# A change to a kernel

A Trainium2 kernel in Tile. Each change is traced through the code before it is run; then its result is given, and at the end why.

## The inputs

From the reference program:

~~~python
kernel_name = 'mk_adj_seq_d4_adj_128_81ed70'
~~~

The reference program's inputs, by name, type and shape:

~~~text
x: float32 [16, 1024, 128]
adj: int32 [1024, 1024]
L0_gnn_Wq: float32 [128, 128]
L0_gnn_Wk: float32 [128, 128]
L0_gnn_Wv: float32 [128, 128]
L0_gnn_Wo: float32 [128, 128]
L0_gnn_bo: float32 [128]
L0_gnn_ln1_g: float32 [128]
L0_gnn_ln1_b: float32 [128]
L0_gnn_W1: float32 [128, 256]
L0_gnn_b1: float32 [256]
L0_gnn_W2: float32 [256, 128]
L0_gnn_b2: float32 [128]
L0_gnn_ln2_g: float32 [128]
L0_gnn_ln2_b: float32 [128]
L1_gnn_W: float32 [128, 128]
L1_gnn_a_src: float32 [128]
L1_gnn_a_dst: float32 [128]
L1_gnn_ln_gamma: float32 [128]
L1_gnn_ln_beta: float32 [128]
L2_gnn_Wq: float32 [128, 128]
L2_gnn_Wk: float32 [128, 128]
L2_gnn_Wv: float32 [128, 128]
L2_gnn_Wo: float32 [128, 128]
L2_gnn_bo: float32 [128]
L2_gnn_ln1_g: float32 [128]
L2_gnn_ln1_b: float32 [128]
L2_gnn_W1: float32 [128, 256]
L2_gnn_b1: float32 [256]
L2_gnn_W2: float32 [256, 128]
L2_gnn_b2: float32 [128]
L2_gnn_ln2_g: float32 [128]
L2_gnn_ln2_b: float32 [128]
L3_gnn_Wq: float32 [128, 128]
L3_gnn_Wk: float32 [128, 128]
L3_gnn_Wv: float32 [128, 128]
L3_gnn_Wo: float32 [128, 128]
L3_gnn_bo: float32 [128]
L3_gnn_ln1_g: float32 [128]
L3_gnn_ln1_b: float32 [128]
L3_gnn_W1: float32 [128, 256]
L3_gnn_b1: float32 [256]
L3_gnn_W2: float32 [256, 128]
L3_gnn_b2: float32 [128]
L3_gnn_ln2_g: float32 [128]
L3_gnn_ln2_b: float32 [128]
~~~

## The kernel

This version passes the check below. Parts that the changes do not touch are left out, as marked.

~~~python
from contextlib import ExitStack
from itertools import islice
import numpy as np
import concourse.bacc as bacc
import concourse.bass as bass
import concourse.tile as tile
from concourse import mybir
from concourse._compat import with_exitstack
from concourse.hw_specs import get_activation_tables
from concourse.bass_utils import run_bass_kernel_spmd
from concourse.masks import make_identity
F32 = mybir.dt.float32
BF16 = mybir.dt.bfloat16
I32 = mybir.dt.int32
AF = mybir.ActivationFunctionType
ALU = mybir.AluOpType
PSUM = bass.MemoryType.PSUM
DRAM = bass.MemoryType.DRAM
P = 128
D = 128
H = 8
HD = 16
FF = 256
F = FF // P
EPS = 1e-5
SLOPE = 0.2
NEG = -(2.0**100)
FLOOR = -(2.0**99)
TINY = 1e-30
ATTN = ("Wq", "Wk", "Wv", "Wo", "bo", "ln1_g", "ln1_b", "W1", "b1", "W2", "b2", "ln2_g", "ln2_b")
GAT = ("W", "a_src", "a_dst", "ln_gamma", "ln_beta")
LAYERS = (("L0", ATTN), ("L1", GAT), ("L2", ATTN), ("L3", ATTN))
B = 16
N = 1024
T = N // P
GR = 2
G = B // GR
HF = 2
GH = G // HF
ROW = G * D
S = 4
J = P // 32
ROWS = (
# ... lines 44 to 48 left out
CAPS = (
# ... lines 50 to 52 left out
TOP = max(map(max, CAPS))
QUADS = TOP // S
MIX = J
def row_of(t, j):
    return ROWS[j][t]
SORTED_CAPS = [0] * (T * J)
MOVES = [0] * (T * J)
# ... lines 60 to 63 left out
COUNT = [[c // S for c in _caps] for _caps in CAPS]
QUARTERS = []
for _t in range(T):
    _q = [(_j, _s) for _j in range(J) for _s in range(S * COUNT[_t][_j], CAPS[_t][_j])]
    _first = _q[0][0]
    QUARTERS.append(_q + [(_first, S * COUNT[_t][_first] + _s) for _s in range(len(_q), S)])
assert all(len(_q) == S for _q in QUARTERS)
SHARED = [sorted({j for j, _ in _q}) for _q in QUARTERS]
PIECES = []
for _t in range(T):
    _c = [(_j, _r) for _r in range(QUADS) for _j in (0, 2, 1, 3) if COUNT[_t][_j] > _r]
    PIECES.append([sorted(_c[_k : _k + 2]) for _k in range(0, len(_c), 2)])
    PIECES[_t].insert(3, [(MIX, 0)])
PLACE = {
    (_t, *_c): _n for _t in range(T) for _n, _c in enumerate(sum(PIECES[_t], []))
}
MOST = max(sum(map(len, _pieces)) for _pieces in PIECES)
MARK = {}
for _t in range(T):
    for _j in range(J):
        for _r in range(COUNT[_t][_j]):
            MARK[_t, _j, _r] = len(MARK)
    for _j in SHARED[_t]:
        MARK[_t, MIX, _j] = len(MARK)
def of_piece(v, piece):
    a, b = piece[0][0], piece[-1][0]
    if len(piece) == 2 and a == b:
        return v[:, a : a + 1].to_broadcast([v.shape[0], 2, v.shape[2]])
    return v[:, a : b + 1 : max(b - a, 1)]
STEPS = 13
GRAPH_STEPS = 7
LATE = (1, 1, 2, 2)
EDGES = 4
AHEAD = 4
LIMIT = 1e25
BOTH = list(get_activation_tables("gen3")).index("natural_log_exp_and_others")
def rows_of(v, n=P):
    return bass.AP(tensor=v.tensor, offset=v.offset, ap=[[0, n], [1, v.shape[0]]])
@with_exitstack
def sparse_path(ctx: ExitStack, tc: tile.TileContext, a: dict, out: bass.AP, flag):
    nc = tc.nc
    const = ctx.enter_context(tc.tile_pool(name="const", bufs=1))
    dram = ctx.enter_context(tc.tile_pool(name="dram", bufs=1, space=DRAM))
    banks = ctx.enter_context(tc.tile_pool(name="banks", bufs=4, space=PSUM))
    ybanks = ctx.enter_context(tc.tile_pool(name="ybanks", bufs=2, space=PSUM))
    accs = ctx.enter_context(tc.tile_pool(name="accs", bufs=1, space=PSUM))
    def bank(shape):
        return banks.tile(shape, F32, tag="ps", name="ps")
    ident = const.tile([P, P], F32, name="ident")
    make_identity(nc, ident)
    centre = const.tile([P, P], F32, name="centre")
    nc.vector.tensor_scalar(centre, ident, 1.0 / D, None, ALU.subtract)
    rep = const.tile([P, J, S, 32], F32, name="rep")
# ... lines 117 to 122 left out
    def rep_of(j, whole=False):
        q = slice(0, P) if whole else slice(32 * j, 32 * j + 32)
        return rep[q, j].rearrange("p s n -> p (s n)")
# ... lines 126 to 131 left out
    root = const.tile([P, 1], F32, name="root")
    nc.vector.memset(root, (EPS / D) ** 0.5)
    idx = const.tile([P, 2, T, J, QUADS], I32, name="idx")
    marks = const.tile([P, len(MARK), 32], F32, name="marks")
    nc.gpsimd.memset(marks, 0.0)
    places = const.tile([P, GR, T], I32, name="places")
    halves = const.tile([P, HF], I32, name="halves")
    bad = const.tile([P, T], F32, name="bad")
    seen = const.tile([P, 2, G * H], F32, name="seen")
    nc.gpsimd.memset(seen, 0.0)
    wts = ctx.enter_context(tc.tile_pool(name="wts", bufs=2))
    states = ctx.enter_context(tc.tile_pool(name="states", bufs=2))
    inputs = ctx.enter_context(tc.tile_pool(name="inputs", bufs=4))
    gathers = ctx.enter_context(tc.tile_pool(name="gathers", bufs=EDGES))
    reps = ctx.enter_context(tc.tile_pool(name="reps", bufs=2))
    ones_ = ctx.enter_context(tc.tile_pool(name="ones_", bufs=1))
    twos = ctx.enter_context(tc.tile_pool(name="twos", bufs=2))
    exps = ctx.enter_context(tc.tile_pool(name="exps", bufs=2))
    scratch = ctx.enter_context(ExitStack())
    s1 = scratch.enter_context(tc.tile_pool(name="s1", bufs=1))
    s3 = scratch.enter_context(tc.tile_pool(name="s3", bufs=3))
    def gather_buffer():
        return gathers.tile([P, max(4 * ROW, J * (ROW + G))], F32, tag="e", name="e")
    little = const.tile([P, T * TOP + 32 + 4 * J * QUADS], F32, name="little")
    at = [0]
    def some(*shape, dtype=F32):
        n = at[0]
        at[0] += int(np.prod(shape))
        t = little[:, n : at[0]]
        t = t if dtype == F32 else t.bitcast(dtype)
        return t.rearrange("p (j k) -> p j k", k=shape[-1])
# ... lines 163 to 165 left out
    def fetch_edges(fetch):
        edges = s3.tile([P, N], I32, tag="edges", name="edges")
        fetch(edges)
        return edges
    def graph(wide):
        def by_columns(t):
            return fetch_edges(
                lambda e: nc.sync.dma_start(e, a["adj"][t * P : (t + 1) * P, :])
            )
# ... lines 175 to 182 left out
        cols_i = s1.tile([P, 2, T], I32, name="cols_i")
# ... lines 184 to 188 left out
        caps = s1.tile([P, T + T * J], F32, name="caps")
        cols = s1.tile([P, 2, T], F32, name="cols")
        nid = s1.tile([P, T], F32, name="nid")
        three = s1.tile([P, T, 3], BF16, name="three")
        deg = s1.tile([P, T], F32, name="deg")
        for t in range(T):
# ... lines 195 to 197 left out
            if t + 3 < T:
                ahead.append(by_columns(t + 3))
            if t == 4:
                nc.sync.dma_start(caps, a["caps"])
# ... lines 202 to 219 left out
        def over_partitions(col):
            ps = bank([T, P])
            nc.tensor.transpose(ps, col, ident)
            turn = s1.tile([T, P], F32, tag="turn", name="turn")
            nc.vector.tensor_copy(turn, ps)
            dst = accs.tile([P, HF, GH * D], F32, tag="acc", name="acc")
            dst = dst.rearrange("p h d -> p (h d)")
            for t in range(T):
                nc.tensor.matmul(
                    dst[:, t * P : (t + 1) * P], sel[:, t, :], turn, start=True, stop=True
                )
            return dst
        key = s1.tile([P, T], F32, name="key")
        nc.vector.scalar_tensor_tensor(key, deg, float(N), nid, ALU.mult, ALU.subtract)
        keys = over_partitions(key)
        rank = s1.tile([P, T], F32, name="rank")
# ... lines 236 to 241 left out
        rank_i = s1.tile([P, T], I32, name="rank_i")
        ranks = s1.tile([P, T], F32, name="ranks")
# ... lines 244 to 258 left out
        where = s1.tile([P, T], F32, name="where")
        nc.vector.tensor_reduce(where, which, mybir.AxisListType.X, ALU.add)
        nc.vector.tensor_tensor(where, where, rank, ALU.add)
        pack = s1.tile([P, T], F32, name="pack")
        nc.vector.tensor_scalar(pack, nid, -1.0, float(2 * N * N + N), ALU.mult, ALU.add)
        nc.vector.scalar_tensor_tensor(pack, where, -2.0 * N, pack, ALU.mult, ALU.add)
        perm = s1.tile([P, T, N], BF16, name="perm")
        ids = bank([P, T, 3])
        for t in range(T):
            nc.vector.tensor_scalar(perm[:, t, :], iota, rank[:, t : t + 1], None, ALU.is_equal)
            for q in range(T):
                if t == 0 and q == 0:
                    zeros = lists[:, 0, :].bitcast(BF16)[:, : T * 3]
                    nc.tensor.matmul(
# ... lines 273 to 275 left out
                nc.tensor.matmul(
                    ids[:, q, :], perm[:, t, q * P : (q + 1) * P], three[:, t, :],
                    start=False, stop=(t == T - 1 and q == T - 1),
                )
            if t == 0:
# ... lines 281 to 283 left out
        node = s1.tile([P, T], F32, name="node")
        sorted_ = s1.tile([P, T, 3], F32, name="sorted")
# ... lines 286 to 289 left out
        node_i = s1.tile([P, T], I32, name="node_i")
        nc.vector.tensor_copy(node_i, node)
        ahead = []
        def by_position(q):
            return fetch_edges(lambda e: nc.gpsimd.indirect_dma_start(
                out=e, out_offset=None, in_=a["adj"][:, :],
                in_offset=bass.IndirectOffsetOnAxis(ap=node_i[:, q : q + 1], axis=0),
            ))
        order = sorted({row_of(0, j) for j in range(J)})
        order += [q for q in range(T) if q not in order]
        ahead = [by_position(q) for q in order[:3]]
        there = s1.tile([P, T], F32, name="there")
# ... lines 302 to 315 left out
        low = s1.tile([P, T], F32, name="low")
# ... lines 317 to 320 left out
        for at, q in enumerate(order):
            v = vs[:, :N]
            nc.vector.scalar_tensor_tensor(v, ahead[at], 0.0, values, ALU.not_equal, ALU.mult)
            if at + 3 < T:
                ahead.append(by_position(order[at + 3]))
            top = -(-max(SORTED_CAPS[q * J : (q + 1) * J]) // 8) * 8
            for k in range(0, top, 8):
                nc.vector.max(lists[:, q, k : k + 8], v)
                if k + 8 < top:
                    last, v = v, vs[:, N:] if k % 16 == 0 else vs[:, :N]
                    nc.vector.match_replace(v, lists[:, q, k : k + 8], last, 0.0)
                yield 1
            if 0 < at < 5:
                yield ("load", "spread", "queries", "slots")[at - 1]
    def slots():
        def spread(q):
            ps = bank([P, J, TOP])
            for j in range(J):
                nc.tensor.matmul(
                    ps[:, j, :], rep_of(j, True), lists[:, row_of(q, j), :],
                    start=True, stop=True,
                )
            return ps
# ... lines 344 to 362 left out
            def flat(v):
                return v.rearrange("p j k -> p (j k)")
# ... lines 365 to 391 left out
    def centred(t, width):
        m = wts.tile([P, width // D], F32, tag=f"mean{width // D}", name="mean")
        rows = t.rearrange("p (f d) -> p f d", d=D)
        nc.vector.tensor_reduce(m, rows, mybir.AxisListType.X, ALU.add)
        nc.vector.tensor_scalar(m, m, 1.0 / D, None, ALU.mult)
        nc.vector.tensor_tensor(
            rows, rows, m.rearrange("p (f o) -> p f o", o=1).to_broadcast([P, width // D, D]),
            ALU.subtract,
        )
    def load_weights(layer):
        t = wts.tile([P, 2 * D], F32, tag="Wkv", name="Wkv")
# ... lines 403 to 406 left out
        for name in ATTN:
            src = a[f"{layer}_gnn_{name}"]
            if name in ("Wq", "Wo", "W1"):
                t = wts.tile([P, src.shape[1]], F32, tag=name, name=name)
                nc.sync.dma_start(t, src)
            elif name == "W2":
                t = wts.tile([P, F, D], F32, tag=name, name=name)
                nc.sync.dma_start(t, src.rearrange("(f p) d -> p f d", p=P))
            elif name == "b1":
                t = wts.tile([P, F], F32, tag=name, name=name)
                with nc.allow_non_contiguous_dma(reason="a bias, once"):
                    nc.sync.dma_start(t, src.rearrange("(f p) -> p f", p=P))
            elif name.startswith("ln") or name in ("b2", "bo"):
                t = wts.tile([P, 1], F32, tag=name, name=name)
                nc.sync.dma_start(t, src.rearrange("(p o) -> p o", o=1))
            else:
                continue
            w[layer, name] = t
        yield
        centred(w[layer, "Wo"], D)
        centred(w[layer, "W2"].rearrange("p f d -> p (f d)"), F * D)
        ps = bank([P, F])
# ... lines 429 to 436 left out
    wg = const.tile([P, D + 2], F32, name="wg")
    def load_graph_weights():
        for name in GAT[3:]:
            t = const.tile([P, 1], F32, name=name)
# ... lines 441 to 443 left out
        ends = const.tile([P, 2], F32, name="ends")
# ... lines 445 to 449 left out
        ps = bank([P, P])
        nc.tensor.transpose(ps, wg[:, :D], ident)
        yield
        wgT = wts.tile([P, P], F32, tag="Wo", name="wgT")
        nc.vector.tensor_copy(wgT, ps)
        ps = bank([P, 2])
        nc.tensor.matmul(ps, wgT, ends, start=True, stop=True)
# ... lines 457 to 460 left out
    for l, (_, names) in enumerate(LAYERS):
        for g in range(GR):
            width = 2 * ROW if names is ATTN else ROW + G
            tables[l, g] = dram.tile([N, width], F32, name=f"table{l}{g}")
    kept = {
        (l, g): dram.tile([T, P, HF, GH * P], F32, name=f"kept{l}{g}")
        for l in range(1, len(LAYERS)) for g in range(GR)
    }
    xs = {}
    srcs = {}
    def project(l, g, t, h, x, kv=None):
# ... lines 472 to 474 left out
        if LAYERS[l][1] is ATTN:
            if kv is None:
                kv = twos.tile([P, 2, GH, D], F32, tag="kv", name="kv")
# ... lines 478 to 494 left out
        kv = twos.tile([P, GH * D + GH], F32, tag="kv", name="kv")
        if h == 0:
            srcs[g, t] = const.tile([P, G], F32, name=f"src{g}{t}")
# ... lines 498 to 512 left out
            yield
        nc.sync.dma_start(table[:, h * GH * D : (h + 1) * GH * D], kv[:, : GH * D])
        nc.sync.dma_start(table[:, ROW + h * GH : ROW + (h + 1) * GH], kv[:, GH * D :])
    def normed(y, dve=False):
        z = twos.tile([P, GH, D], F32, tag="o", name="z")
        total = smalls.tile([P, GH], F32, tag="total", name="total")
        if dve:
            nc.vector.tensor_copy(z, y)
            nc.vector.tensor_tensor(z, z, y, ALU.mult)
            nc.vector.tensor_reduce(total, z, mybir.AxisListType.X, ALU.add)
            nc.vector.tensor_scalar(total, total, 1.0 / D, EPS, ALU.mult, ALU.add)
        else:
            for i in range(GH):
                nc.scalar.activation(
                    z[:, i, :], y[:, i, :], AF.Square, scale=D**-0.5, bias=root,
                    accum_out=total[:, i : i + 1],
                )
        yield
        rstd = smalls.tile([P, GH], F32, tag="rstd", name="rstd")
        nc.scalar.activation(rstd, total, AF.Ln)
        nc.scalar.activation(rstd, rstd, AF.Exp, scale=-0.5)
        if dve:
            nc.vector.tensor_tensor(
                z, y,
                rstd.rearrange("p (g o) -> p g o", o=1).to_broadcast([P, GH, D]), ALU.mult,
            )
            return z
        for i in range(GH):
            nc.scalar.activation(z[:, i, :], y[:, i, :], AF.Copy, scale=rstd[:, i : i + 1])
        return z
    def turned(z, dst, gain=None, shift=None, dve=False):
        ps = bank([P, GH, P])
        for i in range(GH):
            nc.tensor.transpose(ps[:, i, :], z[:, i, :], ident)
        if dve and gain is None:
            nc.vector.tensor_copy(dst, ps)
        elif dve:
            nc.vector.tensor_scalar(dst, ps, gain, shift, ALU.mult, ALU.add)
        elif gain is None:
            nc.scalar.copy(dst, ps)
        else:
            nc.scalar.activation(dst, ps, AF.Identity, bias=shift, scale=gain)
    def over_graphs(v):
        return v.rearrange("p (o d) -> p o d", o=1).to_broadcast([P, GH, D])
    leaving = {}
    def finish(l, g, t, h, z, gain, shift, dve=False):
        if l + 1 < len(LAYERS):
            wanted[0] = True
            while held[0]:
                advance(slow)
            wanted[0] = False
            busy[0] += 1
            xn = states.tile([P, GH, P], F32, tag="xT", name="xT")
            turned(z, xn, gain, shift)
            yield "free"
            yield from project(l + 1, g, t, h, xn)
            busy[0] -= 1
            return
        xn = states.tile([P, GH, P], F32, tag="xT", name="xT")
        turned(z, xn, gain, shift, dve)
        yield
        if h == 0:
            leaving[g, t] = twos.tile([P, HF, GH, D], F32, tag="kv", name="outs")
        o = leaving[g, t]
        turned(xn, o[:, h], dve=dve)
        yield
        yield
        if (l, g, t) == units[-1]:
            nc.gpsimd.indirect_dma_start(
                out=out.rearrange("n (k c) -> (n k) c", k=GR * HF),
                out_offset=bass.IndirectOffsetOnAxis(ap=halves[:, h : h + 1], axis=0),
                in_=o[:, h].rearrange("p g d -> p (g d)"), in_offset=None,
            )
        elif h + 1 == HF:
            nc.gpsimd.indirect_dma_start(
                out=out.rearrange("n (k c) -> (n k) c", k=GR),
                out_offset=bass.IndirectOffsetOnAxis(ap=places[:, g, t : t + 1], axis=0),
                in_=o.rearrange("p h g d -> p (h g d)"), in_offset=None,
            )
    def hidden():
        return ones_.tile([P, F * GH * P], F32, tag="f1", name="f1")
    def queries_of_shared():
        return ones_.tile([P, ROW], F32, tag="qx", name="qx")
    def attention_tail(l, g, t, h, o):
        layer = LAYERS[l][0]
        p = {n: w[layer, n] for n in ATTN if (layer, n) in w}
        xt = xs[l, g, t][:, h]
        last = (l, g, t) == units[-1]
        dve = last and h > 0
        for _ in range(0 if last else h):
            yield
        oT = twos.tile([P, GH, P], F32, tag="oT", name="oT")
        turned(o, oT, dve=dve)
        if dve:
            nc.vector.tensor_scalar(xt, xt, p["bo"], None, ALU.add)
        else:
            nc.scalar.activation(xt, xt, AF.Identity, bias=p["bo"])
        yield
        ps = ybanks.tile([P, GH, D], F32, tag="yps", name="yps")
        for i in range(GH):
            nc.tensor.matmul(ps[:, i, :], oT[:, i, :], p["Wo"], start=True, stop=False)
            nc.tensor.matmul(ps[:, i, :], xt[:, i, :], centre, start=False, stop=True)
        yield
        z = yield from normed(ps, dve)
        yield
        x1 = twos.tile([P, GH, P], F32, tag="oT", name="x1")
        turned(z, x1, p["ln1_g"], p["ln1_b"], dve)
        yield
        f1 = (queries_of_shared if dve else hidden)().rearrange("p (f c) -> p f c", f=F)
        for f in range(F):
            ps = bank([P, GH * P])
            nc.tensor.matmul(
                ps, p["W1"][:, f * P : (f + 1) * P], x1.rearrange("p g n -> p (g n)"),
                start=True, stop=True,
            )
            if dve:
                nc.vector.tensor_scalar(
                    f1[:, f, :], ps, p["b1"][:, f : f + 1], 0.0, ALU.add, ALU.max
                )
            else:
                nc.scalar.activation(f1[:, f, :], ps, AF.Relu, bias=p["b1"][:, f : f + 1])
        yield
        ps = ybanks.tile([P, GH, D], F32, tag="yps", name="yps")
        for i in range(GH):
            for f in range(F):
                nc.tensor.matmul(
                    ps[:, i, :], f1[:, f, i * P : (i + 1) * P], p["W2"][:, f, :],
                    start=(f == 0), stop=False,
                )
            nc.tensor.matmul(ps[:, i, :], x1[:, i, :], centre, start=False, stop=True)
        yield
        z = yield from normed(ps, dve)
        yield
        yield from finish(l, g, t, h, z, p["ln2_g"], p["ln2_b"], dve)
    def graph_tail(l, g, t, h, o):
        for _ in range(h):
            yield
        ps = ybanks.tile([P, GH, D], F32, tag="yps", name="yps")
        nc.tensor.matmul(
            ps.rearrange("p g d -> p (g d)"), ident, o.rearrange("p g d -> p (g d)"),
            start=True, stop=False,
        )
        for i in range(GH):
            nc.tensor.matmul(
                ps[:, i, :], xs[l, g, t][:, h, i, :], centre, start=False, stop=(i == GH - 1)
            )
        yield
        z = yield from normed(ps)
        yield
        yield from finish(l, g, t, h, z, w["L1", "ln_gamma"], w["L1", "ln_beta"])
    def natural(g, t, h, rows, kv=None):
        xn = states.tile([P, GH, P], F32, tag="xT", name="xT")
        turned(rows, xn)
        yield
        yield from project(0, g, t, h, xn, kv)
    def columns(g, h, n=1):
        at = (g * HF + h) * GH * D
        return slice(at, at + n * GH * D)
    busy, held, wanted = [0], [False], [False]
    def at_leisure(g):
        def fetch(k):
            rows = ones_.tile([P, GH, D], F32, tag=("xg", "xh")[k % 2], name="xg")
            if k < T * HF:
                nc.sync.dma_start(
                    rows.rearrange("p g d -> p (g d)"),
                    a["x"][k // HF * P : (k // HF + 1) * P, columns(g, k % HF)],
                )
            return rows
        ahead = [fetch(0), fetch(1)]
        yield
        for k in range(T * HF):
            steps = natural(g, k // HF, k % HF, ahead.pop(0))
            held[0] = True
            next(steps)
            ahead.append(fetch(k + 2))
            yield
            yield from steps
# ... lines 690 to 692 left out
    def at_once(g):
        spare = reps.tile([P, J, ROW], F32, tag="qr", name="spare")
        def fetch(t):
            if t < T:
                nc.sync.dma_start(
                    spare[:, t % J, :], a["x"][t * P : (t + 1) * P, columns(g, 0, HF)]
                )
        for t in range(3):
            fetch(t)
        yield
        for t in range(T):
            fetch(t + 3)
            rows = spare[:, t % J, :].rearrange("p (h g d) -> p h g d", h=HF, g=GH)
            both = []
            for h in range(HF):
                kv = None
                if h:
                    kv = (hidden, queries_of_shared)[t % 2]()
                    kv = kv.rearrange("p (c g d) -> p c g d", c=2, d=D)
                both.append(natural(g, t, h, rows[:, h], kv))
            while both:
                advance(both)
                yield
    def exponents():
        return exps.tile([P, MOST * G * H], F32, tag="ex", name="ex")
    units = [(l, g, t) for l in range(len(LAYERS)) for g in range(GR) for t in range(T)]
    parts = []
    for u, (l, g, t) in enumerate(units):
        todo = list(PIECES[t])
        while todo:
            some = [todo.pop(0)]
            if LAYERS[l][1] is GAT and todo and sum(map(len, some + todo[:1])) <= J:
                some.append(todo.pop(0))
            parts.append((u, some))
    es, prs, exs, qs, qx, ofs, accums = {}, {}, {}, {}, {}, {}, {}
    def is_attention(u):
        return LAYERS[units[u][0]][1] is ATTN
    def loaded(u):
        if u >= len(units):
            return
        l, g, t = units[u]
        xs[units[u]] = inputs.tile([P, HF, GH, P], F32, tag="x", name="x")
        if l == 0:
            x = xs[units[u]]
            nc.gpsimd.indirect_dma_start(
# ... lines 738 to 741 left out
            for h in range(HF):
                yield "idle"
                yield "idle"
                yield
                turned(x[:, h], x[:, h])
# ... lines 747 to 752 left out
    def queries(u):
        l, g, t = units[u]
        if not is_attention(u):
# ... lines 756 to 763 left out
            ofs[u] = smalls.tile([P, J + 1, G], F32, tag="of", name="of")
            nc.scalar.copy(ofs[u], ps)
            return
        qs[u] = reps.tile([P, J, ROW], F32, tag="qr", name="qr")
        for h in range(HF):
            q = ones_.tile([P, GH * D], F32, tag="q", name="q")
            ps = bank([P, GH, D])
            for i in range(GH):
                nc.tensor.matmul(
                    ps[:, i, :], xs[l, g, t][:, h, i, :], w[LAYERS[l][0], "Wq"],
                    start=True, stop=True,
                )
            nc.scalar.copy(q, ps.rearrange("p g d -> p (g d)"))
            yield
            pss = []
            for j in range(J):
                ps = bank([P, GH * D])
                nc.tensor.matmul(ps, rep_of(j), q[32 * j : 32 * j + 32], start=True, stop=True)
                pss.append(ps)
            for j in range(J):
                nc.scalar.copy(qs[u][:, j, h * GH * D : (h + 1) * GH * D], pss[j])
            yield
    def shared(u):
        qx[u] = queries_of_shared()
        of = [j for j, _ in QUARTERS[units[u][2]]]
        for j in sorted(set(of)):
            at = slice(32 * of.index(j), 32 * (S - of[::-1].index(j)))
            if of[: S].count(j) * 32 == at.stop - at.start:
                nc.sync.dma_start(qx[u][at], qs[u][at, j, :])
                continue
            for s in range(S):
                if of[s] == j:
                    at = slice(32 * s, 32 * s + 32)
                    nc.sync.dma_start(qx[u][at], qs[u][at, j, :])
    def gathered(i):
        if i >= len(parts):
            return
        u, pieces = parts[i]
        if u == T:
            while slow:
                while busy[0] and not held[0]:
                    advance(tails)
                advance(slow)
        l, g, t = units[u]
        width = tables[l, g].shape[1]
        many = 2 if is_attention(u) else J
        e = gather_buffer()
        es[i] = e[:, : many * width].rearrange("p (k c) -> p k c", k=many)
# ... lines 812 to 821 left out
    def products(i):
        u, (piece,) = parts[i]
        n = len(piece)
        prs[i] = [prods.tile([P, 2, ROW], F32, tag="pr", name="pr")]
        nc.vector.tensor_tensor(
            prs[i][0][:, :n, :], es[i][:, :n, :ROW],
            qx[u].rearrange("p (o c) -> p o c", o=1) if (MIX, 0) in piece
            else of_piece(qs[u], piece),
            ALU.mult,
        )
    def exs_of(i):
        u, pieces = parts[i]
        t = units[u][2]
        c, n = PLACE[(t, *pieces[0][0])], sum(map(len, pieces))
        return exs[u][:, c : c + n, :], n
    def exponentials(i):
        u, pieces = parts[i]
        t = units[u][2]
        heads = H if is_attention(u) else 1
        sc = smalls.tile([P, es[i].shape[1], G * heads], F32, tag="sc", name="sc")
        if u not in exs:
            exs[u] = exponents()[:, : MOST * G * heads].rearrange("p (c a) -> p c a", a=G * heads)
        ex, n = exs_of(i)
        if is_attention(u):
            nc.vector.tensor_reduce(
                sc[:, :n, :], prs[i][0][:, :n, :].rearrange("p k (a d) -> p k a d", d=HD),
# ... lines 848 to 850 left out
        else:
            k = 0
            for piece in pieces:
                m = k + len(piece)
                nc.vector.tensor_tensor(
                    sc[:, k:m, :], es[i][:, k:m, ROW:], of_piece(ofs[u], piece), ALU.add
# ... lines 857 to 862 left out
    def weighted(i, k0):
# ... lines 864 to 867 left out
        m = min(2, n - k0)
        base, d = (ROW, HD) if is_attention(u) else (0, D)
        if not is_attention(u):
            prs.setdefault(i, []).append(prods.tile([P, 2, ROW], F32, tag="pr", name="pr"))
# ... lines 872 to 879 left out
    def marked(t, chunk, outs, rhss):
        j, r = chunk
        for mark, j in (
            [(MARK[t, j, r], j)] if j < J else [(MARK[t, MIX, k], k) for k in SHARED[t]]
        ):
            mine = [c for c in sum(PIECES[t], []) if c[0] == j or c[0] == MIX and j in SHARED[t]]
            nc.tensor.matmul(
                outs[32 * j : 32 * j + 32], marks[:, mark, :], rhss,
                start=(chunk == mine[0]), stop=(chunk == mine[-1]),
            )
    def summed(i):
        u, pieces = parts[i]
        t = units[u][2]
        r = pieces[-1][-1][1]
        if is_attention(u) and i + 1 < len(parts) and pieces[-1][-1][0] != MIX:
            v, ((first, *_), *_) = parts[i + 1]
            if v == u and first[1] == r and first[0] != MIX and i - 1 not in prs:
                return
        if u not in accums:
            accums[u] = accs.tile([P, HF, GH * D], F32, tag="acc", name="acc")
        chunks = []
        for k in range(i, -1, -1):
            if k not in prs:
                break
            tiles = prs.pop(k)
            chunks = [
# ... lines 906 to 909 left out
                marked(t, c, accums[u][:, h, :], rows[:, h * GH * D : (h + 1) * GH * D])
    def divided(u):
        l, g, t = units[u]
        heads, d = (H, HD) if is_attention(u) else (1, D)
        den = bank([P, G * heads])
        for n, c in enumerate(sum(PIECES[t], [])):
            marked(t, c, den, exs[u][:, n, :])
        both = smalls.tile([P, 2, G * heads], F32, tag="both", name="both")
        yield
        nc.vector.reciprocal(both[:, 1, :], den)
        for h in range(HF):
            o = twos.tile([P, GH, D], F32, tag="o", name="o")
            nc.vector.tensor_tensor(
                o.rearrange("p g (a d) -> p (g a) d", d=d),
                accums[u][:, h, :].rearrange("p (a d) -> p a d", d=d),
                both[:, 1, h * GH * heads : (h + 1) * GH * heads]
                .rearrange("p (a o) -> p a o", o=1)
                .to_broadcast([P, GH * heads, d]),
                ALU.mult,
            )
            tails.append((attention_tail if heads > 1 else graph_tail)(l, g, t, h, o))
        nc.scalar.copy(both[:, 0, :], den)
        yield
        n = G * heads
        nc.gpsimd.tensor_tensor(seen[:, :, :n], seen[:, :, :n], both, ALU.add)
    tails = []
    fronts = []
    loads = []
    slow = []
    free = []
    def advance(gens):
        for gen in list(gens):
            got = next(gen, "end")
            if got == "end":
                gens.remove(gen)
            elif got == "free":
                free.append(gen)
    pace = [0.0, 0.0]
    def idle():
        return slow if held[0] or not busy[0] else []
    def others():
        pace[0] += pace[1]
        while pace[0] >= 1.0:
            advance(tails)
            pace[0] -= 1.0
        while True:
            gens = fronts or loads or idle()
            if not gens:
                break
            got = next(gens[0], "end")
            if got == "end":
                gens.pop(0)
                continue
            if got == "idle":
                advance(idle())
            break
        for _ in range(eager[0]):
            advance(idle())
    eager = [1]
    with tc.manual_schedule():
        wide = [gather_buffer() for _ in range(EDGES)]
        setup, entry, weights = graph(wide), at_once(0), load_weights("L0")
        next(setup)
        next(weights)
        next(entry)
        more = [weights, load_graph_weights()]
        rest = slots()
        for i, room in enumerate(setup):
            if i == T:
                for gen in more:
                    next(gen)
            if room == "load":
                for _ in loaded(0):
                    next(entry, None)
            elif room == "queries":
                for _ in entry:
                    pass
                for _ in queries(0):
                    pass
            elif isinstance(room, str):
                next(rest)
            else:
                for _ in range(room):
                    next(entry, None)
        for _ in entry:
            pass
        scratch.close()
        prods = ctx.enter_context(tc.tile_pool(name="prods", bufs=4))
        smalls = ctx.enter_context(tc.tile_pool(name="smalls", bufs=3))
        slow.append(at_leisure(1))
        second = loaded(1)
        next(second)
        for i in range(AHEAD - 1):
            gathered(i)
# ... lines 1004 to 1008 left out
        for i in range(len(parts) + 2):
            here = i < len(parts)
            u = parts[i][0] if here else len(units)
            if here:
                l = units[u][0]
                eager[0] = 1 if u < 2 else 0
                if i and parts[i - 1][0] != u:
                    begun = i
                    if u < T - 1:
                        fronts.append(islice(rest, 4))
                    if l + 1 < len(LAYERS) and LAYERS[l + 1][1] is ATTN:
                        if units[u][1:] == (0, 1):
                            more = load_weights(LAYERS[l + 1][0])
                            next(more)
                            next(more)
                        if units[u][1:] == (0, 4):
                            fronts.append(more)
                if is_attention(u):
                    products(i)
            if i > 1:
                summed(i - 2)
                done = parts[i - 2][0]
                if parts[i - 1 : i] == [] or parts[i - 1][0] != done:
                    closing = divided(done)
                    next(closing)
            others()
            if here:
                exponentials(i)
            if here and i == begun + 1:
                if is_attention(u):
                    shared(u)
                while loads:
                    advance(loads)
                if u + 1 < len(units):
                    fronts.append(queries(u + 1))
                loads.append(loaded(u + 2))
                if u:
                    advance(loads)
            others()
            if 0 < i <= len(parts):
                weighted(i - 1, 0)
                if not is_attention(parts[i - 1][0]):
                    others()
                    weighted(i - 1, 2)
                gathered(i - 1 + AHEAD)
                for _ in sizes:
                    pass
            if closing is not None and here:
                while any(gen not in free for gen in tails):
                    advance(tails)
                next(closing)
                sizes, closing = closing, None
                passes = 3 if is_attention(u) else 4
                steps = STEPS if is_attention(done) else GRAPH_STEPS
                steps -= LATE[units[done][0]]
                pace[:] = 0.0, steps / (passes * sum(part[0] == u for part in parts) - 1)
            others()
            if i + 1 >= len(parts) or parts[i + 1][0] != u:
                while fronts:
                    advance(fronts)
        while tails:
            advance(tails)
        for _ in closing:
            pass
        while tails:
            advance(tails)
    fine = smalls.tile([P, 2, G * H], F32, tag="both", name="fine")
    nc.vector.tensor_scalar(fine, seen, LIMIT, None, ALU.is_lt)
    counts = const.tile([P, 3], F32, name="counts")
    nc.vector.tensor_reduce(counts[:, 0:1], fine, mybir.AxisListType.XY, ALU.min)
    nc.vector.tensor_reduce(counts[:, 1:2], bad, mybir.AxisListType.X, ALU.max)
    nc.vector.tensor_scalar(counts[:, 2:3], counts[:, 0:1], -1.0, 1.0, ALU.mult, ALU.add)
    nc.vector.tensor_tensor(counts[:, 0:1], counts[:, 2:3], counts[:, 1:2], ALU.add)
    one = const.tile([P, 1], F32, name="one")
    nc.vector.memset(one, 1.0)
    ps = bank([1, 1])
    nc.tensor.matmul(ps, counts[:, 0:1], one, start=True, stop=True)
    nc.vector.tensor_copy(flag, ps)
@with_exitstack
def dense_path(ctx: ExitStack, tc: tile.TileContext, a: dict, out: bass.AP):
    nc = tc.nc
    adj = a["adj"]
    x = a["x"].rearrange("n (b d) -> b n d", d=D)
    out = out.rearrange("n (b d) -> b n d", d=D)
    HS = 32
    G = 2
    J = H // G
    W = 512
    NW = N // W
    TW = W // P
    assert NW == 2
    const = ctx.enter_context(tc.tile_pool(name="const", bufs=1))
    two = ctx.enter_context(tc.tile_pool(name="two", bufs=2))
    nodes = ctx.enter_context(tc.tile_pool(name="nodes", bufs=4))
    one = ctx.enter_context(tc.tile_pool(name="one", bufs=1))
    probs = ctx.enter_context(tc.tile_pool(name="probs", bufs=4))
    small = ctx.enter_context(tc.tile_pool(name="small", bufs=4))
    big = ctx.enter_context(tc.tile_pool(name="big", bufs=3, space=PSUM))
    sm = ctx.enter_context(tc.tile_pool(name="sm", bufs=2, space=PSUM))
    def bank(shape, dtype=F32):
        return sm.tile(shape, dtype, tag="sm", name="ps")
    def rows(v, n=P):
        return bass.AP(tensor=v.tensor, offset=v.offset, ap=[[0, n], [1, v.shape[0]]])
    def over_nodes(t):
        return t.rearrange("p (o d) -> p o d", o=1).to_broadcast([P, T, D])
    ident = const.tile([P, P], F32, name="ident")
    make_identity(nc, ident)
    identb = const.tile([P, P], BF16, name="identb")
    nc.vector.tensor_copy(identb, ident)
    behind = const.tile([P, 1], F32, name="behind")
# ... lines 1119 to 1121 left out
    power = const.tile([P, T], F32, name="power")
    nc.vector.memset(power, -0.5)
    tops, vals = [], []
    for i in range(2):
        t = const.tile([P, T, G, P], F32, name=f"top{i}")
        nc.gpsimd.memset(t, 0.0)
        tops.append(t)
        v = const.tile([P, T, H, HS], F32, name=f"val{i}")
        nc.gpsimd.memset(v, 0.0)
        nc.gpsimd.memset(v[:, :, :, HD : HD + 1], 1.0)
        vals.append(v)
    mask = const.tile([P, T, N], BF16, name="mask")
    maskT = const.tile([P, T, N], BF16, name="maskT")
    for t in range(T):
        edges = probs.tile([P, N], I32, tag="p", name="edges")
# ... lines 1137 to 1139 left out
        ps = bank([P, T, P], BF16)
# ... lines 1141 to 1144 left out
    for layer, names in LAYERS:
        for name in names:
            src = a[f"{layer}_gnn_{name}"]
            tag = f"{layer}{name}"
            if name in ("Wq", "Wk"):
                t = const.tile([P, G, J, HS], F32, name=tag)
# ... lines 1151 to 1156 left out
            elif name in ("Wv", "Wo", "W", "W1"):
                t = const.tile([P, src.shape[1]], F32, name=tag)
                nc.sync.dma_start(t, src)
            elif name == "W2":
                t = const.tile([P, F, D], F32, name=tag)
                nc.sync.dma_start(t, src.rearrange("(f p) d -> p f d", p=P))
            elif name == "b1":
                t = const.tile([P, F], F32, name=tag)
                with nc.allow_non_contiguous_dma(reason="a bias, once"):
                    nc.sync.dma_start(t, src.rearrange("(f p) -> p f", p=P))
            elif name == "a_src":
                t = const.tile([P, 1], F32, name=tag)
                nc.sync.dma_start(t, src.rearrange("(p o) -> p o", o=1))
            elif name == "a_dst":
                c = const.tile([P, 1], F32, name=tag + "c")
                nc.sync.dma_start(c, src.rearrange("(p o) -> p o", o=1))
                t = const.tile([P, P], F32, name=tag)
                nc.vector.tensor_copy(t, c.to_broadcast([P, P]))
            else:
                t = const.tile([P, D], F32, name=tag)
                nc.sync.dma_start(t, rows(src))
            w[layer, name] = t
    def transposed(src, dst):
        for i in range(NW):
            ps = bank([P, TW, P])
            for k in range(TW):
                nc.tensor.transpose(ps[:, k, :], src[:, i * TW + k, :], ident)
            nc.scalar.copy(dst[:, i * W : (i + 1) * W], ps.rearrange("p k n -> p (k n)"))
    def layer_norm(y, gain, shift, dst):
        mv = small.tile([P, T, 2], F32, tag="mv", name="mv")
        for t in range(T):
            st = small.tile([P, 6], F32, tag="st", name="st")
            nc.vector.bn_stats(st, y[:, t, :])
            nc.vector.bn_aggr(mv[:, t, :], st)
        rstd = small.tile([P, T], F32, tag="rstd", name="rstd")
# ... lines 1192 to 1199 left out
    def attention(p, xr, i):
        top, val = tops[i % 2], vals[i % 2]
        xT = one.tile([P, N], F32, tag="xT", name="xT")
        transposed(xr, xT)
        xb = one.tile([P, T, D], F32, tag="xb", name="xb")
        nc.gpsimd.tensor_tensor(xb, xr, over_nodes(p["bo"]), ALU.add)
        q = two.tile([P, G, N], F32, tag="q", name="q")
        k = two.tile([P, G, N], F32, tag="k", name="k")
# ... lines 1208 to 1231 left out
        for t in range(T):
            for g in range(G):
                so_far = small.tile([P, J], F32, tag="so_far", name="so_far")
                for c in range(NW):
                    cols = slice(c * W, (c + 1) * W)
                    s = [big.tile([P, 2, W], F32, tag="big", name="s") for _ in range(J // 2)]
# ... lines 1238 to 1243 left out
                    for j in range(J):
                        at = j * HS + HD
                        last = c == NW - 1
                        nc.vector.tensor_tensor_reduce(
                            out=s[j // 2][:, j % 2, :], in0=s[j // 2][:, j % 2, :], in1=mask[:, t, cols],
                            scale=1.0, scalar=so_far[:, j : j + 1] if c else FLOOR,
                            op0=ALU.add, op1=ALU.max,
                            accum_out=top[:, t, g, at : at + 1] if last else so_far[:, j : j + 1],
                        )
        for g in range(G):
# ... lines 1254 to 1261 left out
        o = one.tile([P, T, D], F32, tag="o", name="o")
        for g in range(G):
            for c in range(NW):
# ... lines 1265 to 1267 left out
                def scores(t):
                    s = [big.tile([P, 2, W], F32, tag="big", name="s") for _ in range(J // 2)]
# ... lines 1270 to 1279 left out
                    for half in range(J // 2):
                        e[t, half] = probs.tile([P, 2, W], F32, tag="p", name="e")
# ... lines 1282 to 1291 left out
                sums = two.tile([P, W], F32, tag="sums", name="sums")
# ... lines 1293 to 1298 left out
                rec = small.tile([P, TW, J, 1], F32, tag="rec", name="rec")
# ... lines 1300 to 1308 left out
        oT = one.tile([P, N], F32, tag="oT", name="oT")
        transposed(o, oT)
        y = one.tile([P, T, D], F32, tag="y", name="y")
# ... lines 1312 to 1321 left out
        x1 = one.tile([P, T, D], F32, tag="oT", name="x1")
        layer_norm(y, p["ln1_g"], p["ln1_b"], x1)
        x1T = one.tile([P, N], F32, tag="x1T", name="x1T")
        transposed(x1, x1T)
        nc.gpsimd.tensor_tensor(x1, x1, over_nodes(p["b2"]), ALU.add)
        f1 = one.tile([P, F, N], F32, tag="f1", name="f1")
# ... lines 1328 to 1335 left out
        y = one.tile([P, T, D], F32, tag="y", name="y")
# ... lines 1337 to 1348 left out
        xn = nodes.tile([P, T, D], F32, tag="x", name="x")
        layer_norm(y, p["ln2_g"], p["ln2_b"], xn)
        return xn
    def graph_attention(p, xr, i):
        xT = one.tile([P, N], F32, tag="xT", name="xT")
        transposed(xr, xT)
        h = one.tile([P, T, D], F32, tag="o", name="h")
        hT = one.tile([P, N], F32, tag="oT", name="hT")
        to = one.tile([P, N], F32, tag="x1T", name="to")
# ... lines 1358 to 1372 left out
        ps = bank([P, T])
# ... lines 1374 to 1377 left out
        of = small.tile([P, T], F32, tag="of", name="of")
        nc.vector.tensor_copy(of, ps)
        y = one.tile([P, T, D], F32, tag="y", name="y")
        for t in range(T):
            s = probs.tile([P, N], F32, tag="p", name="s")
            nc.scalar.activation(s, to, AF.Identity, bias=of[:, t : t + 1])
            nc.vector.scalar_tensor_tensor(s, s, SLOPE, s, ALU.mult, ALU.max)
            m = small.tile([P, 1], F32, tag="m", name="m")
# ... lines 1386 to 1389 left out
            neg = small.tile([P, 1], F32, tag="neg", name="neg")
            nc.vector.tensor_scalar(neg, m, -1.0, None, ALU.mult)
            total = small.tile([P, 1], F32, tag="total", name="total")
            e = probs.tile([P, N], F32, tag="p", name="e")
            nc.scalar.activation(e, s, AF.Exp, bias=neg, accum_out=total)
            eT = two.tile([P, T, P], F32, tag="eT", name="eT")
# ... lines 1396 to 1404 left out
            rec = small.tile([P, 1], F32, tag="rec1", name="rec")
# ... lines 1406 to 1411 left out
        xn = nodes.tile([P, T, D], F32, tag="x", name="x")
        layer_norm(y, p["ln_gamma"], p["ln_beta"], xn)
        return xn
    with tc.For_i(0, B, 2) as b0:
        xr = []
        for b in range(2):
            t = nodes.tile([P, T, D], F32, tag="x", name="x")
            nc.sync.dma_start(
                t, x[bass.ds(b0 + b, 1)].rearrange("o (t p) d -> p (o t) d", p=P)
            )
            xr.append(t)
        i = 0
        for layer, names in LAYERS:
            p = {name: w[layer, name] for name in names}
            for b in range(2):
                xr[b] = (attention if names is ATTN else graph_attention)(p, xr[b], i)
                i += 1
        for b in range(2):
# ... lines 1430 to 1432 left out
def kernel(**inputs):
    nc = bacc.Bacc("TRN2", target_bir_lowering=False, num_devices=1, dynamic_dma_scratch_size=8192)
    arrays, aps = {}, {}
    def given(name, v):
        v = np.ascontiguousarray(v)
        arrays[f"in_{name}"] = v
        aps[name] = nc.dram_tensor(
            f"in_{name}", v.shape, mybir.dt.from_np(v.dtype), kind="ExternalInput"
        ).ap()
# ... lines 1442 to 1447 left out
    out = nc.dram_tensor("out", [N, B * D], F32, kind="ExternalOutput").ap()
    with tile.TileContext(nc) as tc:
        with tc.tile_pool(name="last", bufs=1) as last:
            flag = last.tile([1, 1], I32, name="flag")
# ... lines 1452 to 1458 left out
~~~

## The check

Each version is built for the chip and then run in the instruction-level simulator with its race detector on. The run must end, and the outputs must be finite and agree with the reference within bounds. A version can fail by a data race, a semaphore race, a deadlock, NaN or inf, wrong values, a read of memory that it has not written, or a refusal by the build. The simulator fills memory that was never written with NaN and refuses most reads of bytes that still belong to an earlier tile. Tile gives a tile its slot at its first write; tiles of one tag take their slots in the order in which the code first writes them, while other ready work may be reordered; a deadlock over slots is found when the kernel is built.

## Change 1, to the kernel above

~~~diff
--- before.py
+++ after.py
@@ -531,6 +531,7 @@
         rstd = smalls.tile([P, GH], F32, tag="rstd", name="rstd")
         nc.scalar.activation(rstd, total, AF.Ln)
         nc.scalar.activation(rstd, rstd, AF.Exp, scale=-0.5)
+        yield
         if dve:
             nc.vector.tensor_tensor(
                 z, y,
@@ -599,10 +600,9 @@
         xt = xs[l, g, t][:, h]
         last = (l, g, t) == units[-1]
         dve = last and h > 0
-        for _ in range(0 if last else h):
-            yield
         oT = twos.tile([P, GH, P], F32, tag="oT", name="oT")
         turned(o, oT, dve=dve)
+        yield
         if dve:
             nc.vector.tensor_scalar(xt, xt, p["bo"], None, ALU.add)
         else:
@@ -631,7 +631,7 @@
                 )
             else:
                 nc.scalar.activation(f1[:, f, :], ps, AF.Relu, bias=p["b1"][:, f : f + 1])
-        yield
+            yield
         ps = ybanks.tile([P, GH, D], F32, tag="yps", name="yps")
         for i in range(GH):
             for f in range(F):
@@ -640,7 +640,8 @@
                     start=(f == 0), stop=False,
                 )
             nc.tensor.matmul(ps[:, i, :], x1[:, i, :], centre, start=False, stop=True)
-        yield
+            if i % 2:
+                yield
         z = yield from normed(ps, dve)
         yield
         yield from finish(l, g, t, h, z, p["ln2_g"], p["ln2_b"], dve)
@@ -713,6 +714,9 @@
             while both:
                 advance(both)
                 yield
+    PLAN = (
+        "aaqbabaqqb", "aqa", "qb", "a", "bbaabaqb", "abqq", "a", "baaqbb", "qqa", "", "bqqbqaaab", "", "", "q", "bbb",
+    )
     def exponents():
         return exps.tile([P, MOST * G * H], F32, tag="ex", name="ex")
     units = [(l, g, t) for l in range(len(LAYERS)) for g in range(GR) for t in range(T)]
@@ -782,7 +786,8 @@
                 pss.append(ps)
             for j in range(J):
                 nc.scalar.copy(qs[u][:, j, h * GH * D : (h + 1) * GH * D], pss[j])
-            yield
+                if j % 2:
+                    yield
     def shared(u):
         qx[u] = queries_of_shared()
         of = [j for j, _ in QUARTERS[units[u][2]]]
@@ -928,6 +933,7 @@
                 ALU.mult,
             )
             tails.append((attention_tail if heads > 1 else graph_tail)(l, g, t, h, o))
+            half_of[tails[-1]] = h
         nc.scalar.copy(both[:, 0, :], den)
         yield
         n = G * heads
@@ -945,13 +951,41 @@
             elif got == "free":
                 free.append(gen)
     pace = [0.0, 0.0]
+    opening = [None]
+    half_of = {}
+    def step(gen, gens):
+        got = next(gen, "end")
+        if got == "end":
+            gens.remove(gen)
+        elif got == "free":
+            free.append(gen)
+    def planned(beyond="abq"):
+        n = opening[0]
+        opening[0] += 1
+        for c in PLAN[n] if n < len(PLAN) else beyond:
+            if c == "q":
+                aside()
+                continue
+            for gen in tails:
+                if half_of[gen] == "ab".index(c):
+                    step(gen, tails)
+                    break
     def idle():
         return slow if held[0] or not busy[0] else []
     def others():
+        if opening[0] is not None:
+            planned()
+            for _ in range(eager[0]):
+                advance(idle())
+            return
         pace[0] += pace[1]
         while pace[0] >= 1.0:
             advance(tails)
             pace[0] -= 1.0
+        aside()
+        for _ in range(eager[0]):
+            advance(idle())
+    def aside():
         while True:
             gens = fronts or loads or idle()
             if not gens:
@@ -963,8 +997,6 @@
             if got == "idle":
                 advance(idle())
             break
-        for _ in range(eager[0]):
-            advance(idle())
     eager = [1]
     with tc.manual_schedule():
         wide = [gather_buffer() for _ in range(EDGES)]
@@ -1055,17 +1087,29 @@
                     pass
             if closing is not None and here:
                 while any(gen not in free for gen in tails):
-                    advance(tails)
+                    if opening[0] is None:
+                        advance(tails)
+                    else:
+                        planned("ab")
                 next(closing)
                 sizes, closing = closing, None
                 passes = 3 if is_attention(u) else 4
                 steps = STEPS if is_attention(done) else GRAPH_STEPS
                 steps -= LATE[units[done][0]]
                 pace[:] = 0.0, steps / (passes * sum(part[0] == u for part in parts) - 1)
+                if is_attention(done) and opening[0] is None:
+                    for gen in list(tails):
+                        if gen in free:
+                            for _ in gen:
+                                pass
+                            tails.remove(gen)
+                opening[0] = 0 if is_attention(done) else None
             others()
             if i + 1 >= len(parts) or parts[i + 1][0] != u:
                 while fronts:
                     advance(fronts)
+        while opening[0] < len(PLAN):
+            planned()
         while tails:
             advance(tails)
         for _ in closing:
~~~

### Trace

1. Hunks in order.
 - `normed`: a `yield` between the rstd activations and the scaling of `z`.
 - `attention_tail`: the stagger `for _ in range(0 if last else h)` goes; a `yield` follows `turned(o, oT)`; one per `f` of the W1 loop; one per two `i` of the W2 loop. Tags `o`, `oT`, `yps`, `f1` or `qx`.
 - `PLAN`: 15 strings.
 - `queries`: the final `yield` becomes one after `j=1` and one after `j=3`; tag `ps`, 4 banks.
 - `divided`: `half_of[tails[-1]] = h`.
 - `opening`, `step`, `planned`, `aside`; `others` splits.
 - Main loop: `planned("ab")` in the wait for `free`, draining of old graph tails, setting `opening[0]`, running out the plan.

2. Segments of a non-last attention tail, GH = 4, F = 2: 1 `oT`; 2 `xt` bias; 3 `yps` with Wo; 4 squares into `z`; 5 Ln/Exp; 6 scale `z`; 7 `x1`; 8 and 9 `f1` for f=0 and f=1; 10 W2 for i=0,1; 11 W2 for i=2,3; 12 squares; 13 Ln/Exp; 14 scale; 15 `xn`, `yield "free"`; then `project`. In the last layer `finish` gives 15 `xn`, 16 `leaving`, 17 empty, 18 the DMA, so 18 segments.

3. PLAN by hand, letters a and b only.
 - Op 0: a1 a2 b1 a3 b2 a4 b3. Op 1: a5 a6. Op 2: b4. Op 3: a7.
 - Op 4: b5 b6 a8 a9 b7 a10, a `q`, b8.
 - Op 5: a11 b9. Op 6: a12. Op 7: b10 a13 a14 b11 b12. Op 8: a15.
 - Op 10: b13 b14 a16 a17 a18 b15. Op 14: b16 b17 b18.
 Each half gets 18 steps, which equals the last layer's count. The `project` lines that settle the other layers' count are partly left out.

4. Tags with two slots. `oT` holds one tile per half (1 to 3, then 7 to 11). `o` holds one per half (`divided` to 1, 4 to 7, 12 to 15). `yps` holds one per half (3 to 6, 10 to 14). Next unit's `o` tiles come from the second `next(closing)`, after `while any(gen not in free for gen in tails)`. Two slots suffice for any interleaving. `total` and `rstd` have three slots and at most one live tile per half; the new yield in `normed` lengthens the life of `rstd` only within this bound.

5. Tag `f1`: `ones_` has `bufs=1`, and both halves of a non-last unit call `hidden()`. Does b8 come before a11? By step 3 it does: op 4 ends with b8, and a11, which reads `f1[:, f, i * P : (i + 1) * P]` for i=2,3, opens op 5. So the Relu of b8 on ScalarE waits for matmuls of a11 emitted later.

6. Is that wait a cycle? b8 puts its W1 matmul on TensorE into a `ps` bank, then the Relu waits on ScalarE. a11 needs `f1` of half a (written in a8, a9), `x1` and `yps`, all ready earlier. TensorE therefore reaches a11 if nothing between on TensorE needs ScalarE work queued behind the Relu.

7. What lies between ops 4 and 5? Op 0 is the last `others()` of iteration begun+1; an attention part has three, so op 4 is the first and op 5 the second of begun+3 minus one, that is, of the part after ops 1 to 3. Correction: ops 1, 2, 3 fill iteration begun+2 and op 4, op 5 are the first two of begun+3. Between them stands `exponentials(i)`: a VectorE reduction and, by its name, a ScalarE exponential (partly left out), with no TensorE use printed. a11 is then the very first thing in op 5. TensorE passes; the Relu gets its slot; the Trainium skill describes engines as separate instruction streams joined by semaphores, so a wait on a later-emitted instruction of another engine is no cycle by itself.

8. With a graph unit after the last attention unit there are four `others()` per part, so op 4 ends begun+2 and op 5 follows `summed(i - 2)`, and possibly `queries` from `while fronts`. `summed` reads products of `weighted`, emitted before op 4 and dependent on exponentials queued ahead of b8. The graph branch of `queries` ends in `nc.scalar.copy(ofs[u], ps)`; its matmul inputs are left out. No printed line makes a TensorE instruction there wait on b8.

9. Do leftovers of the previous unit change the order? `planned` steps the first generator of the wanted half. After four parts (12 ops) b has reached 15, so an old b may hold three steps; the new b starts three later, which puts b8 behind a11. An old a is finished by op 10. If `project` had more than three segments, both halves would shift alike; those lines are left out.

10. Unstaggered `advance(tails)` on attention tails: both halves at segment 8 together would put b's `f1` write ahead of a's reads. `opening[0]` is set to 0 for every attention `done` immediately after its tails appear, so `planned` drives them. The inner loop in `gathered` at `u == T` advances equally while `busy[0]`, that is, when a half is already in `project`; with an old b the lag only adds distance. In the final loop the last unit's half b has `dve`, so it takes `queries_of_shared` and not `hidden`.

11. `queries` with two banks held across a yield: a tail step takes one bank and evacuates it in the same segment; `den` may also be live. Do four `pss` banks meet `den`? `queries(u+1)` is appended in the iteration where `closing` opens, after its first `others()`, and the remaining `q` before the second `next(closing)` is one on the traced counts: it yields after the `q` copy, with one evacuated bank. `while fronts` still finishes every `qs` before `products` reads it.

12. New names. `half_of` is filled as each tail is appended, `free` keeps generator identities, and the last `done` is attention, so `opening[0] < len(PLAN)` compares integers. From graph to attention, free graph tails are drained before `opening` becomes 0. `leaving[g, t]` is made in a16, before b16.

13. PSUM: the W2 loop finishes each `i` group, `stop=True`, before the next `start=True`; by the Trainium skill's PSUM page, `first_mm` clears bits and not data, so columns finished before the yield survive. The scaling in 6 or 14 reads `yps` after the matmuls through tracked tiles.

14. Weighing: the riskiest access is the write of `f1` in b8 before a11's reads with one slot. It is closed by op 5, `"abqq"`, whose first letter emits a11 with no TensorE dependency on the waiting Relu. The residue is unseen `project` step counts and the build's handling of this slot, which would show as a deadlock. A pass is expected.

Verdict before the run: it passes the check (chance of passing: 69 in 100).

### Result

The version passed the check. It also gave the right result on a Trainium2 chip.

## Why change 1 passed

A near version deadlocked:

~~~text
DeadlockException: Deadlock detected!
Tile f1_1538 (needed by I-1541, InstActivation from kernel.py::633) is waiting for a slot of tag 'f1' (without tag= or offset=, a tile's tag is its name) of pool 'ones_' (bufs=1); all of that tag's slots are held by f1_1518.
Tile e_1637 (needed by I-1640, InstDMACopy from kernel.py::821) is waiting for a slot of tag 'e' (without tag= or offset=, a tile's tag is its name) of pool 'gathers' (bufs=4); all of that tag's slots are held by e_1311, e_1402, e_1487, e_1571.
[cut]
~~~

From that version to this one:

~~~diff
--- before.py
+++ after.py
@@ -716,6 +716,5 @@
                 yield
     PLAN = (
-        "aqb", "aqb", "aqb", "aqb", "aqb", "aqb", "aqb", "aqb", "aqb", "aqb", "aqb", "aqb", "aqb",
-        "aqb", "aqb",
+        "aaqbabaqqb", "aqa", "qb", "a", "bbaabaqb", "abqq", "a", "baaqbb", "qqa", "", "bqqbqaaab", "", "", "q", "bbb",
     )
     def exponents():
@@ -961,8 +960,8 @@
         elif got == "free":
             free.append(gen)
-    def planned():
+    def planned(beyond="abq"):
         n = opening[0]
         opening[0] += 1
-        for c in PLAN[n] if n < len(PLAN) else "abq":
+        for c in PLAN[n] if n < len(PLAN) else beyond:
             if c == "q":
                 aside()
@@ -1089,5 +1088,8 @@
             if closing is not None and here:
                 while any(gen not in free for gen in tails):
-                    advance(tails)
+                    if opening[0] is None:
+                        advance(tails)
+                    else:
+                        planned("ab")
                 next(closing)
                 sizes, closing = closing, None
@@ -1096,9 +1098,17 @@
                 steps -= LATE[units[done][0]]
                 pace[:] = 0.0, steps / (passes * sum(part[0] == u for part in parts) - 1)
-                opening[0] = 0 if is_attention(done) and is_attention(u) else None
+                if is_attention(done) and opening[0] is None:
+                    for gen in list(tails):
+                        if gen in free:
+                            for _ in gen:
+                                pass
+                            tails.remove(gen)
+                opening[0] = 0 if is_attention(done) else None
             others()
             if i + 1 >= len(parts) or parts[i + 1][0] != u:
                 while fronts:
                     advance(fronts)
+        while opening[0] < len(PLAN):
+            planned()
         while tails:
             advance(tails)
~~~

The two halves of a unit that is not the last share the single `f1` slot (`ones_` has `bufs=1`, `hidden()`). With the stagger removed, the order of emission rests on `PLAN`. Half b's first Relu (b8) cannot start until half a's last reads of `f1` (a11) are done. Inside `tc.manual_schedule()` ScalarE issues its instructions in the order written, so any ScalarE work of half a that a11 needs must be emitted before b8.

In `"bbaabaqb", "abqq"` the order is a8, a9, b7, a10, b8, then a11. Both of a's Relus are ahead of b8, and a11 issues only matmuls, so nothing it needs is queued behind the waiting Relu.

The near version's `"aqb"` emits a8, b8, a9: a's second Relu sits behind b8's, which waits for a slot that a10 and a11 can release only after a9. The message says this much: `f1_1538`, needed by an InstActivation, waits while `f1_1518` holds the slot. That these are halves b and a is likely, and so is the queued `e_1637` being a consequence. `planned("ab")` and `opening[0] = 0 if is_attention(done) else None` keep the attention tails of every unit but the last off the equal stepping of `advance(tails)` until they are past `f1`; the last unit's two halves do not share `f1`. The rule comes from the message (slots) and the code (`PLAN`, and `tc.manual_schedule()`, which keeps ScalarE in the written order).

The trace in hindsight. The forecast was right. Steps 5 to 7 decided it: b8 before a11, with a8 and a9 already emitted. They never spelt out the order that does fail, a9 behind b8; step 10 only touched it as equal stepping.

Step 11 is false in "is one on the traced counts": with step 9's four parts, the only string after `queries` is appended is `PLAN[11]`, `""`, so zero `q`. Only where the catch-up loop runs, as for the last layer's tails, which never yield `"free"`, does `PLAN[13]` add the one. The placing of op 4 in step 7's second sentence is muddled, but its correction counts right. Step 7 also misses work between ops 4 and 5: while `u < 2`, `eager[0]` is 1 and `others` follows `planned()` with `advance(idle())`, which can step `at_leisure`, whose `turned` transposes on TensorE between b8 and a11; the pass shows that this did not block. Step 10's "for every attention `done`" does not hold for the last unit, whose tails appear after the loop and are stepped by `advance(tails)`; its closing sentence on `dve` covers that case.

Step 9's three remaining steps and "both halves would shift alike" rest, outside the last layer, on `project`, partly left out; steps 7 and 8 lean on `exponentials` and `queries`, partly left out. The pass settles the build's handling of the slot.

To carry over. When a change inside `tc.manual_schedule()` reorders two generators that share a one-slot tag, list the order of emission per engine and check that no instruction the slot's release needs sits behind the instruction waiting for that slot on an engine whose order is so fixed.
